# A change to a kernel

A Trainium2 kernel in raw Bass. Each change is traced through the code before it is run; then its result is given, and at the end why.

## The inputs

From the reference program:

~~~python
kernel_name = 'mk_macaron_d1_jaxref_r4_c71fda'
_drawn_inputs = setup_inputs
def setup_inputs(seed: int=0):
    np.random.seed(seed)
    _w = jnp.asarray
    def _L0_attn_setup():
        import jax, jax.numpy as jnp
        import numpy as np
        D_MODEL = 256
        key = jax.random.key(seed)
        kx, kq, kk, kv, ko = jax.random.split(key, 5)
        s = 1.0 / np.sqrt(D_MODEL)
        return {'x': jax.random.normal(kx, (4, 1024, D_MODEL), dtype=jnp.float32), 'W_q': jax.random.normal(kq, (D_MODEL, D_MODEL), dtype=jnp.float32) * s, 'W_k': jax.random.normal(kk, (D_MODEL, D_MODEL), dtype=jnp.float32) * s, 'W_v': jax.random.normal(kv, (D_MODEL, D_MODEL), dtype=jnp.float32) * s, 'W_o': jax.random.normal(ko, (D_MODEL, D_MODEL), dtype=jnp.float32) * s}
    _L0_attn_in = _L0_attn_setup()
    def _L0_ffn_setup():
        import jax, jax.numpy as jnp
        import numpy as np
        B, S, H, FF, E = (4, 1024, 256, 1024, 8)
        EPS = 1e-05
        key = jax.random.key(seed)
        ks = jax.random.split(key, 8)
        std = 0.02
        return {'x': jax.random.normal(ks[0], (B, S, H), jnp.float32), 'norm_weight': jnp.ones((H,), jnp.float32), 'router_w': jax.random.normal(ks[1], (E, H), jnp.float32) * std, 'router_b': jnp.zeros((E,), jnp.float32), 'fc1_w': jax.random.normal(ks[2], (E, FF, H), jnp.float32) * std, 'fc1_b': jnp.zeros((E, FF), jnp.float32), 'fc2_w': jax.random.normal(ks[3], (E, H, FF), jnp.float32) * std, 'fc2_b': jnp.zeros((E, H), jnp.float32)}
    _L0_ffn_in = _L0_ffn_setup()
    _d = {'L0_attn_x': _L0_attn_in['x'], 'L0_attn_W_q': _L0_attn_in['W_q'], 'L0_attn_W_k': _L0_attn_in['W_k'], 'L0_attn_W_v': _L0_attn_in['W_v'], 'L0_attn_W_o': _L0_attn_in['W_o'], 'L0_ffn_norm_weight': _L0_ffn_in['norm_weight'], 'L0_ffn_router_w': _L0_ffn_in['router_w'], 'L0_ffn_router_b': _L0_ffn_in['router_b'], 'L0_ffn_fc1_w': _L0_ffn_in['fc1_w'], 'L0_ffn_fc1_b': _L0_ffn_in['fc1_b'], 'L0_ffn_fc2_w': _L0_ffn_in['fc2_w'], 'L0_ffn_fc2_b': _L0_ffn_in['fc2_b']}
    _x0 = _d['L0_attn_x']
    _d['L0_attn_x'] = jax.random.normal(jax.random.fold_in(jax.random.key(seed), 1), (32, 512, 256), dtype=_x0.dtype)
    del _x0
    return _d
def setup_inputs(seed=0):
    import zlib
    import numpy as np
    out = dict(_drawn_inputs(seed))
    spreads = {'L0_ffn_norm_weight': (1.0, 0.2),
     'L0_ffn_router_b': (0.0, 0.525),
     'L0_ffn_fc1_b': (0.0, 0.276),
     'L0_ffn_fc2_b': (0.0, 0.1)}
    factors = {}
    for name, (base, spread) in spreads.items():
        noise = np.random.default_rng([zlib.crc32(name.encode()), seed]).standard_normal(out[name].shape)
        drawn = base * np.exp(spread * noise) if base else spread * noise
        out[name] = jnp.asarray(drawn.astype(out[name].dtype))
    for name, factor in factors.items():
        out[name] = (out[name] * factor).astype(out[name].dtype)
    return out
~~~

## The kernel

This version passes the check below. Parts that the changes do not touch are left out, as marked.

~~~python
from contextlib import ExitStack
import concourse.bass as bass
from concourse import mybir
from concourse.alu_op_type import AluOpType as ALU
F32 = mybir.dt.float32
F16 = mybir.dt.float16
BF16 = mybir.dt.bfloat16
I32 = mybir.dt.int32
U32 = mybir.dt.uint32
U8 = mybir.dt.uint8
I16 = mybir.dt.int16
ACT = mybir.ActivationFunctionType
# ... lines 13 to 15 left out
        self.engine, self.sem, self.n = engine, sem, 0
# ... lines 17 to 24 left out
def wait(engine, sem, value):
    if value > 0:
        engine.wait_ge(sem, value)
def macaron(nc, x, wq, wk, wv, wo, wo_t, norm_w, router_t, router_b, fc1_t, fc1_b, fc2_t, fc2_b, out):
    P = 128
    B, S, D = x.shape
    T = B * S
    NE, _, FF = fc1_t.shape
    CAP = T // NE
    NT = T // P
    KD = D // P
    KF = FF // P
    TG = S // P
    NG = T // S
    NC = CAP // S
    SLOTS = CAP // P
# ... lines 41 to 48 stand in the diff
    SEARCH = sum(ROUNDS)
    OPENS = (0, ROUNDS[0], ROUNDS[0] + ROUNDS[1])
    UNITS = [4.0 ** (n - 1 - i) for n in ROUNDS for i in range(n)]
# ... lines 52 to 58 stand in the diff
    LEAD = 7
    assert KD == 2 and TG == 4 and NC == 4 and PER * NE == P and NT == P
    xf = x.rearrange("b s d -> (b s) d")
# ... lines 62 to 70 left out
    with ctx:
        def sb(name, shape, dt, stack=ctx):
            return stack.enter_context(nc.sbuf_tensor(name, shape, dt))
        def sem(name):
            return ctx.enter_context(nc.semaphore(name))
        ident = sb("ident", [P, P], F32)
# ... lines 77 to 79 left out
        before = sb("before", [P, P], F32)
# ... lines 81 to 100 left out
        nw = sb("nw", [P, KD], F32)
        nws = sb("nws", [P, KD], F32)
        rb = sb("rb", [P, NE], F32)
        b1 = sb("b1", [P, NE, KF], F32)
# ... lines 105 to 117 left out
        zs = sb("zs", [P, WIDE + 2, TG], F32)
        r16 = sb("r16", [P, KD, 2, NE], F32)
        r16_h = sb("r16_h", [P, KD, 2, NE], F16)
# ... lines 121 to 133 stand in the diff
        gsum = sb("gsum", [P, NE // 2, P], F32, ffn)
        ginv = sb("ginv", [P, P], F32, ffn)
        counts = sb("counts", [P, NE, P], F16, ffn)
        first = sb("first", [P, NE, 1], F32, ffn)
        last_of = sb("last_of", [P, NE, 1], F32, ffn)
        tile_of = sb("tile_of", [P, SLOTS * P], F16, ffn)
        below = sb("below", [P, SLOTS * P], F16, ffn)
        seen = sb("seen", [P, NC, P], F16, ffn)
        found = sb("found", [P, SLOTS], F32, ffn)
        tally = sb("tally", [P, 3], F16, ffn)
        tok_f = sb("tok_f", [P, SLOTS], F32, ffn)
        tok = sb("tok", [P, 3, SLOTS], I32, ffn)
        gate_at = sb("gate_at", [P, 3, SLOTS], I32, ffn)
        weight = sb("weight", [P, 3, SLOTS], F32, ffn)
        p_r = sb("p_r", [P, NE, P], F32, ffn)
        above = sb("above", [P, NE, P], F32, ffn)
        equal = sb("equal", [P, NE, P], F32, ffn)
        scan = sb("scan", [P, NE, P], F32, ffn)
# ... lines 152 to 162 stand in the diff
        rowv = sb("rowv", [P, 2, P], F32, rout)
        thr = sb("thr", [P, 1], I32, rout)
        cand = sb("cand", [P, 3], F32, rout)
# ... lines 166 to 182 left out
        ffn.close()
# ... lines 184 to 209 left out
        def bank(i):
            return ps[i // 2][:, i % 2, :]
# ... lines 212 to 225 left out
        s_first = [sem(f"s_first{t}") for t in range(TG)]
        s_mask, s_gsum, s_ginv = sem("s_mask"), sem("s_gsum"), sem("s_ginv")
        s_gate, s_gate_d = sem("s_gate"), sem("s_gate_d")
        s_weight = [sem(f"s_weight{c}") for c in range(NC)]
# ... lines 230 to 245 stand in the diff
        s_u, s_uh, s_ul = sem("s_u"), sem("s_uh"), sem("s_ul")
        s_v, s_vh, s_vl = sem("s_v"), sem("s_vh"), sem("s_vl")
        s_zrh, s_zrl, s_zc = sem("s_zrh"), sem("s_zrl"), sem("s_zc")
# ... lines 249 to 252 left out
        def landed_rows(n):
            whole, layer = 16 * TG * (n // 2 + 1), n // (NC * NE)
            return whole - 16 * TG * (layer + 1) if n % 2 == 0 else whole
# ... lines 256 to 266 left out
        def flat(t):
            return t.rearrange("p a b -> p (a b)")
# ... lines 269 to 274 left out
        def _(sp):
            steps = Steps(sp, None)
            for dst, src in ((nw[:, :], norm_w), (rb[:, :], router_b.rearrange("(a e) -> a e", a=1).broadcast_to([P, NE])),
                             (b1[:, :, :], fc1_b),
                             (rw[:, :, :], router_t.rearrange("(k p) e -> p k e", p=P))):
                sp.dma_start(dst, src).then_inc(s_small, 16)
            def attention_weights():
                for dst, src in ((wst[:, 0], wq.rearrange("(k p) e -> p k e", p=P)),
# ... lines 283 to 286 left out
                    sp.dma_start(dst, src).then_inc(s_wst, 16)
            def scan_turns(i):
                for u in range(WIDE):
                    g = WIDE * i + u
                    wait(sp, s_z, g - WIDE + 1)
                    sp.dma_start(xin[:, u], packed(xf, g)).then_inc(s_in[u], 16)
                    if on(g - LEAD):
                        z_out(g - LEAD, (u - LEAD) % 2)
            def z_out(g, v):
                sp.wait_ge(s_z, g + 1)
                sp.dma_start(packed(z_d, g), zz[:, v]).then_inc(s_zst[v], 16)
# ... lines 298 to 302 left out
                z_out(g, g % 2)
            sp.dma_start(x1_d.rearrange("(a b) d -> a (b d)", b=8), xf.rearrange("(a b) d -> a (b d)", b=8)).then_inc(s_copy, 16)
            for u in range(2):
# ... lines 306 to 345 stand in the diff
                wait(sp, s_x2, TG * (c - WIDE + 1))
                sp.dma_start(xa[:, c % WIDE, :, 0:D], group(x1_d, c)).then_inc(s_in[c % WIDE], 16)
            def columns(dst, src, done):
                for t in range(TG):
                    sp.dma_start_transpose(dst[:, :, :, t * P:(t + 1) * P].rearrange("p h k s -> p (h k) s"),
                                           src[:, t].rearrange("p h d -> p (h d)")).then_inc(done, 16)
            def att_turn(c):
# ... lines 353 to 355 left out
                if on(r):
                    sp.wait_ge(s_x2, TG * (r + 1))
                    sp.dma_start(group(outf, r), x2[:, r % 2, :, 0:D]).then_inc(s_x2st[r % 2], 16)
                if on(r - 1):
                    sp.wait_ge(s_z2, r)
                    sp.dma_start(group(z_d, r - 1), z2[:, (r - 1) % 2]).then_inc(s_zst[(r - 1) % 2], 16)
                if on(z):
                    sp.wait_ge(s_zrl, z + 1)
                    wait(sp, s_s, TG * (z - 2))
                    columns(zc[:, z % 3], zr, s_zc)
# ... lines 366 to 369 left out
            for u in range(2):
                sp.wait_ge(s_x2st[u], 16 * (NG // 2))
                sp.wait_ge(s_zst[u], 16 * NG)
# ... lines 373 to 376 left out
        def _(pool):
# ... lines 378 to 412 left out
            def row_factors(at, n, zat, inverse=None):
# ... lines 414 to 421 left out
                return pool.tensor_tensor(zb[:, at:at + n, :], minus_m, zs[:, zat:zat + n, :], ALU.mult)
# ... lines 423 to 430 left out
            def gate_sums(layer):
                pool.wait_ge(s_mask, layer + 1)
                steps.link(pool.tensor_tensor(gate[:, :, :], equal[:, :, :], p_r[:, :, :], ALU.mult))
# ... lines 434 to 439 left out
            def gates(layer):
                pool.wait_ge(s_ginv, layer + 1)
                pool.tensor_tensor(gate[:, :, :], gate[:, :, :], ginv[:, :].unsqueeze(1).broadcast_to([P, NE, P]), ALU.mult).then_inc(s_gate, 1)
            def ffn_rows(layer, rows, acc):
                N0, E0 = layer * NC * NE, layer * NE
                LAST = NC * NE
# ... lines 446 to 452 stand in the diff
                        landed = s_first[t] if n == N0 else s_xe[n % 2]
                        pool.indirect_dma_start(xe[:, n % 2, t, :], None, rows,
                                                bass.IndirectOffsetOnAxis(ap=tok[:, E % 3, k:k + 1].bitcast(U32), axis=0)).then_inc(landed, 16)
                def weights(n):
                    E, c = divmod(n, NC)
                    pool.wait_ge(s_idx, n + 1)
# ... lines 459 to 464 left out
                def scatter(n):
                    E, c = divmod(n, NC)
                    for t in range(TG):
                        k = TG * c + t
                        if t == 0 or n >= N0 + LAST - 2:
                            pool.wait_ge(s_ys, TG * (n + 1) if n < N0 + LAST - 2 else TG * n + t + 1)
# ... lines 471 to 473 left out
                gather(N0)
                gather(N0 + 1)
                gather(N0 + 2)
# ... lines 477 to 502 left out
            def att_turn(c):
# ... lines 504 to 510 left out
                if on(z):
                    pool.wait_ge(s_zrh, z + 1)
                    pool.tensor_tensor(zr[:, :, 1, :], zz[:, z % 2], zr[:, :, 0, :], ALU.subtract).then_inc(s_zrl, 1)
# ... lines 514 to 524 left out
        def _(act):
            steps = Steps(act, s_act)
            def copy(dst, src, **kw):
                return act.activation(dst, src, ACT.Copy, **kw)
# ... lines 529 to 533 left out
            copy(nbias[:, 0:1], nws[:, 0:1]).then_inc(s_split, 1)
# ... lines 535 to 540 left out
            def th(g, u):
                for k in range(KD):
# ... lines 543 to 545 left out
                    copy(zt_h[:, u, k, :], ps[u][:, k, :]).then_inc(s_th, 1)
# ... lines 547 to 566 left out
            def route(layer):
# ... lines 568 to 570 left out
                octets = flat(ps[1][:, :, :]).bitcast(U8).rearrange("p (n four) -> p n four", four=4)
                act.wait_ge(s_pt, 2 * layer + 2)
                for i in range(SEARCH):
                    part = sum(i >= o for o in OPENS) - 1
                    key = top[:, :].bitcast(I16) if part == 0 else keys[part - 1][:, :]
# ... lines 576 to 578 left out
                    with nc.allow_low_precision(reason="sums of signs up to 1024 are exact in float16"):
                        act.activation(junk_a[:, :], key, ACT.Sign, bias=at[:, 2:3], scale=-1.0, accum_out=signs[:, 2:3])
                        act.activation(junk_b[:, :], key[:, SHARE:KEYS], ACT.Sign, bias=at[:, 1:2], scale=-1.0,
                                       accum_out=signs[:, 1:2]).then_inc(s_signs, 1)
                    if i < 2:
                        last = copy(byte[:, i, :], octets[:, :, 1 - i])
                    if i == 1:
                        last.then_inc(s_bytes, 1)
                    if i == 2:
                        copy(flat(p_r[:, :, :]), flat(ps[0][:, :, :])).then_inc(s_prr, 1)
# ... lines 589 to 623 stand in the diff
                    if t == 0:
                        act.wait_ge(s_weight[c], 16 * TG * (E + 1))
                        wait(act, s_sc[n % 2], 16 * TG * (n // 2))
# ... lines 627 to 653 stand in the diff
            def hi_half(ready, n, dst, done, k):
                act.wait_ge(ready, KD * n + (k + 1))
                copy(dst[:, k, :], bank(4 + k)).then_inc(done, 1)
            def v_hi(n, h):
                act.wait_ge(s_v, KD * n + (h + 1))
                copy(v_h[:, n % 2, 2 * h:2 * h + 2, 0:D], bank(4 + h).rearrange("p (t d) -> p t d", d=D)).then_inc(s_vh, 1)
            def v_router_hi(n):
# ... lines 661 to 663 left out
                copy(v_h[:, n % 2, :, D:D + NE], products[:, :, 1, :]).then_inc(s_vrh, 1)
            def pth(a, q):
                act.wait_ge(s_ptp, TG * a + (q + 1))
                wait(act, s_o, TG * a + (q - 1))
                copy(pt_h[:, q % 2, 0:P * (q + 1)], bank(6 + q % 2)[:, 0:P * (q + 1)]).then_inc(s_pth, 1)
            def rows(dst, src, at, zat, part):
                for t in part:
                    last = act.activation(dst[:, t, :], src[:, t, 0:D], ACT.Identity, bias=zb[:, at, t:t + 1], scale=zs[:, zat, t:t + 1])
                return last
            def att_turn(c):
                z, f, a, r = c - 1, c - 3, c - 4, c - 5
                def exponent(q):
# ... lines 676 to 679 left out
                    act.activation(pr[:, q, 0:P * (q + 1)], bank(q)[:, 0:P * (q + 1)], ACT.Exp,
                                   bias=nbias[:, q:q + 1], scale=SCORE, accum_out=rsum[:, a % 2, q:q + 1]).then_inc(s_prob, 1)
# ... lines 682 to 704 left out
                if on(z):
                    act.wait_ge(s_z, z + (NG + 1))
                    wait(act, s_zc, 16 * TG * z)
                    copy(zr[:, :, 0, :], zz[:, z % 2]).then_inc(s_zrh, 1)
# ... lines 709 to 723 left out
        def _(dve):
# ... lines 725 to 736 left out
            def attention_weights():
                dve.wait_ge(s_gmh, 1)
                for n, (lo, hi) in enumerate(((g_l, g_h), (m_l, m_h))):
                    for k in range(KD):
                        last = dve.scalar_tensor_tensor(lo[:, k, :], bank(4 + n)[:, k * D:(k + 1) * D], WS, hi[:, k, :],
                                                        ALU.mult, ALU.subtract)
                last.then_inc(s_rrd, 1)
            def router_columns(step):
                dve.wait_ge(s_rr, step)
                if step == 1:
                    for k in range(KD):
                        last = dve.scalar_tensor_tensor(r16[:, k, 0, :], bank(4)[:, 0:NE], -1.0 / D, rws[:, k, :], ALU.mult, ALU.add)
                elif step == 2:
                    last = dve.tensor_copy(wo_r[:, :, :], bank(4)[:, NE:NE + KD * NE].rearrange("p (k e) -> p k e", k=KD))
                else:
                    link(dve.tensor_copy(r16[:, :, 1, :], bank(4)[:, 4 * NE:4 * NE + KD * NE].rearrange("p (k e) -> p k e", k=KD)))
                    link(dve.tensor_copy(r16_h[:, :, :, :], r16[:, :, :, :]))
                    last = dve.tensor_tensor(r16_l[:, :, :, :], r16[:, :, :, :], r16_h[:, :, :, :], ALU.subtract)
# ... lines 755 to 763 left out
            def tl(g, u):
                for k in range(KD):
                    dve.wait_ge(s_th, KD * g + (k + 1))
                    dve.tensor_tensor(zt_l[:, u, k, :], ps[u][:, k, :], zt_h[:, u, k, :], ALU.subtract).then_inc(s_tl, 1)
            def group_logits(g, b, earlier=0):
                dve.wait_ge(s_lg, g + (earlier + 1))
                dve.scalar_tensor_tensor(logits[:, bass.ds(g * TG, TG), :], bank(b)[:, 0:TG * NE].rearrange("p (t e) -> p t e", t=TG), 1.0 / WS,
                                         rb[:, :].unsqueeze(1).broadcast_to([P, TG, NE]), ALU.mult, ALU.add).then_inc(s_lge, 1)
# ... lines 772 to 796 left out
            def route(layer):
# ... lines 798 to 804 left out
                dve.tensor_tensor(by_tile, by_tile, over_e(mx), ALU.subtract).then_inc(s_route, 1)
# ... lines 806 to 808 left out
                dve.tensor_tensor(by_tile, by_tile, over_e(inv), ALU.mult).then_inc(s_route, 1)
# ... lines 810 to 816 left out
                for part in range(3):
                    ranked = top[:, :].bitcast(I16) if part == 0 else key[:, :]
                    for i in range(ROUNDS[part]):
# ... lines 820 to 834 left out
                        else:
                            dve.scalar_tensor_tensor(cand[:, :], unit[:, rounds - 1, :], passed[:, :], next3[:, :],
                                                     ALU.mult, ALU.add).then_inc(s_cut, 1)
                            dve.wait_ge(s_cut, (SEARCH - 1) * layer + rounds)
                    if part < 2:
# ... lines 840 to 849 left out
                        dve.tensor_tensor(key[:, :], over, byte[:, part, :], ALU.add).then_inc(s_cut, 1)
# ... lines 851 to 855 left out
                dve.tensor_scalar(thr_m[:, :], ones[:, :], thr[:, :].bitcast(F32), None, ALU.mult).then_inc(s_route, 1)
# ... lines 857 to 860 left out
            def first_choice(layer):
                thr_0, lim_0, base_0 = thr_b[:, 0:1], lim[:, 0:1], base[:, 0:1]
                p_0, above_0, equal_0, scan_0 = (a[:, 0, :] for a in (p_r, above, equal, scan))
                with nc.allow_low_precision(reason="counts up to 128 are exact in float16"):
# ... lines 865 to 871 left out
                    dve.scalar_tensor_tensor(equal_0, scan_0, 1.0, above_0, ALU.mult, ALU.add, accum_out=tally[:, 2:3]).then_inc(s_aux, 1)
# ... lines 873 to 888 left out
            def choice_4(layer):
# ... lines 890 to 892 left out
                dve.tensor_tensor(n_equal[:, rest], scan[:, rest, P - 1], prev[:, rest], ALU.subtract).then_inc(s_aux, 1)
            def choice_5(layer):
                wait_tr(layer, 3)
                link(dve.tensor_scalar(need[:, rest], bank(0)[:, 1:NE], -1.0, float(CAP), ALU.mult, ALU.add))
                link(dve.tensor_tensor(lim[:, rest], need[:, rest], prev[:, rest], ALU.add))
                link(dve.tensor_tensor(scan[:, rest, :], scan[:, rest, :], wide(lim[:, rest]), ALU.is_le))
            def choice_6(layer):
                link(dve.tensor_tensor(scan[:, rest, :], scan[:, rest, :], equal[:, rest, :], ALU.mult))
                dve.tensor_tensor(equal[:, rest, :], scan[:, rest, :], above[:, rest, :], ALU.add).then_inc(s_mask, 1)
                dve.wait_ge(s_mask, layer + 1)
            def choice_7(layer):
                link(dve.tensor_tensor_scan(flat(scan[:, rest, :]), flat(equal[:, rest, :]), flat(equal[:, rest, :]), 0.0, ALU.add, ALU.bypass))
                link(dve.tensor_copy(prev[:, 2:NE], scan[:, 1:NE - 1, P - 1]))
                dve.tensor_tensor(n_mask[:, rest], scan[:, rest, P - 1], prev[:, rest], ALU.subtract).then_inc(s_aux, 1)
            def choice_8(layer):
# ... lines 908 to 911 left out
                link(dve.tensor_tensor(base[:, rest], at, prev[:, rest], ALU.subtract))
                link(dve.tensor_tensor(counts[:, rest, 0:P - 1], scan[:, rest, 0:P - 1],
                                       base[:, rest].unsqueeze(2).broadcast_to([P, NE - 1, P - 1]), ALU.add))
            def gate_scale(layer):
# ... lines 916 to 922 stand in the diff
                slots = slice(q0 * S, q1 * S)
                wait(dve, s_pick, NC * E)
                steps.done(dve.tensor_scalar(tile_of[:, slots], slot_row[:, slots], first[:, e, :], None, ALU.is_ge))
                link(dve.tensor_scalar(below[:, slots], slot_row[:, slots], last_of[:, e, :], None, ALU.is_lt))
                dve.tensor_tensor(tile_of[:, slots], tile_of[:, slots], below[:, slots], ALU.mult).then_inc(s_tiles, q1 - q0)
            def count_slots(e, E, q):
                dve.wait_ge(s_pick, NC * E + q + 1)
                for j in range(SLOTS // NC):
                    k = q * (SLOTS // NC) + j
                    steps.done(dve.tensor_scalar(seen[:, j, 0:P - 1], bank(6)[:, j * P:j * P + P - 1], slot_id[:, k:k + 1], 0.0,
                                                 ALU.is_le, ALU.add, accum_out=found[:, k:k + 1]))
                steps.sync()
                part = slice(q * (SLOTS // NC), (q + 1) * (SLOTS // NC))
                dve.tensor_tensor(tok_f[:, part], found[:, part], bank(6).rearrange("p (j n) -> p j n", n=P)[:, :, P - 1],
                                  ALU.add).then_inc(s_seen, 1)
                if q == 0:
                    for u in range(2):
                        wait(dve, s_sc[u], 16 * TG * (NC // 2) * (E - 2))
                    for c in range(NC):
                        wait(dve, s_weight[c], 16 * TG * (E - 2))
                dve.wait_ge(s_seen, NC * E + q + 1)
                dve.tensor_copy(tok[:, E % 3, part], tok_f[:, part])
                dve.tensor_scalar(gate_at[:, E % 3, part], tok_f[:, part], first_row[:, e, :], None, ALU.add).then_inc(s_idx, 1)
# ... lines 946 to 977 stand in the diff
                    if (m, t) == (0, 2):
                        choice_4(layer)
                    if (m, t) == (1, 0):
                        choice_5(layer)
                    if (m, t) == (1, 1):
                        choice_6(layer)
                        count_slots(0, E0, 3)
                    if (m, t) == (1, 2):
                        choice_7(layer)
                    if (m, t) == (1, 3):
                        choice_8(layer)
                        gate_scale(layer)
                        tiles(1, E0 + 1)
                    if m >= 2 and t % 2 == 1:
                        count_slots(1, E0 + 1, 2 * (m - 2) + t // 2)
# ... lines 993 to 1010 stand in the diff
                    more = ahead < E0 + NE
# ... lines 1012 to 1035 stand in the diff
            def lo_half(ready, n, dst, hi, done, k):
                dve.wait_ge(ready, KD * n + (k + 1))
                dve.tensor_tensor(dst[:, k, :], bank(4 + k), hi[:, k, :], ALU.subtract).then_inc(done, 1)
            def v_lo(n, h):
                dve.wait_ge(s_vh, KD * n + (h + 1))
                part = slice(2 * h, 2 * h + 2)
                dve.tensor_tensor(v_l[:, n % 2, part, 0:D], bank(4 + h).rearrange("p (t d) -> p t d", d=D), v_h[:, n % 2, part, 0:D],
                                  ALU.subtract).then_inc(s_vl, 1)
            def router_products(n):
# ... lines 1045 to 1047 left out
                dve.scalar_tensor_tensor(xa[:, n % WIDE, :, D:D + NE], products[:, :, 0, :], 1.0 / WS,
                                         sigma[:, n % WIDE, :].unsqueeze(2).broadcast_to([P, TG, NE]), ALU.mult, ALU.mult)
                dve.tensor_tensor(v_l[:, n % 2, :, D:D + NE], products[:, :, 1, :], v_h[:, n % 2, :, D:D + NE], ALU.subtract).then_inc(s_lge, 1)
            def ptl(a, q):
                dve.wait_ge(s_pth, TG * a + (q + 1))
                dve.tensor_tensor(pt_l[:, q % 2, 0:P * (q + 1)], bank(6 + q % 2)[:, 0:P * (q + 1)],
                                  pt_h[:, q % 2, 0:P * (q + 1)], ALU.subtract).then_inc(s_ptl, 1)
            def residual(a, q, v, ring):
# ... lines 1056 to 1064 left out
                dve.scalar_tensor_tensor(x2[:, v, q, :], bank(q)[:, 0:D + NE], rinv[:, q:q + 1], xa[:, ring, q, :],
                                         ALU.mult, ALU.add).then_inc(s_x2, 1)
            def att_turn(c):
                f, a, r = c - 3, c - 4, c - 5
                v, ring = a % 2, a % WIDE
                def biases(q):
# ... lines 1071 to 1074 left out
                    dve.tensor_scalar(nbias[:, q:q + 1], nmax[:, q:q + 1], SCORE, None, ALU.mult).then_inc(s_max, 1)
# ... lines 1076 to 1114 left out
        def _(pe):
            def split3(dst, lhs, rhs, first=True, last=True):
                (lh, ll), (rh, rl) = lhs, rhs
                pe.matmul(dst, lh, rh, start=first, stop=False)
                pe.matmul(dst, lh, rl, start=False, stop=False)
                return pe.matmul(dst, ll, rh, start=False, stop=last)
# ... lines 1121 to 1183 left out
            def route(layer):
# ... lines 1185 to 1188 left out
                for e in range(NE):
                    last = pe.transpose(ps[0][:, e // 4, (e % 4) * P:(e % 4 + 1) * P], logits[:, :, e], ident[:, :])
# ... lines 1191 to 1197 left out
                pe.transpose(bank(5)[:, 0:P], thr_m[:, :], ident[:, :]).then_inc(s_trp, 1)
# ... lines 1199 to 1208 left out
            def other_places(layer):
                pe.wait_ge(s_aux, 4 * layer + 4)
                pe.matmul(bank(0)[:, NE + 1:2 * NE], before[:, :], per_expert[:, 6, 1:NE], start=True, stop=True).then_inc(s_trp, 1)
# ... lines 1212 to 1240 stand in the diff
                    wait(pe, s_seen, NC * E + q)
                    for j in range(SLOTS // NC):
# ... lines 1243 to 1250 stand in the diff
                    for t in range(TG):
                        if m < LAST:
                            fc1(n, 2 * t)
# ... lines 1254 to 1259 stand in the diff
                            other_limits(layer)
                        if (m, t) == (1, 0):
                            pick(E0, 3)
                        if (m, t) == (1, 3):
                            other_places(layer)
                        if 2 <= m < NC and t % 2 == 0:
                            pick(E0 + 1, 2 * (m - 2) + t // 2)
            route(0)
            ffn(0)
            stage_end(pe, 2)
            def scores(a, v, q):
# ... lines 1271 to 1273 left out
                dst = bank(q)[:, 0:P * (q + 1)]
                for k in range(KD):
                    cols = slice(q * P, (q + 1) * P)
                    split3(dst, (u_h[:, k, cols], u_l[:, k, cols]),
# ... lines 1278 to 1287 left out
            def values(a, q):
# ... lines 1289 to 1292 left out
                for k in range(q + 1):
                    cols = slice(k * P, (k + 1) * P)
# ... lines 1295 to 1312 left out
            def v_part(f, h):
                pe.wait_ge(s_ul, KD * f + (h + 1))
                for t in (2 * h, 2 * h + 1):
                    for k in range(KD):
                        cols = slice(t * P, (t + 1) * P)
# ... lines 1318 to 1382 left out
~~~

## The check

Each version is built for the chip and then run in the instruction-level simulator with its race detector on. The run must end, and the outputs must be finite and agree with the reference within bounds. A version can fail by a data race, a semaphore race, a deadlock, NaN or inf, wrong values, a read of memory that it has not written, or a refusal by the build. The simulator fills memory that was never written with NaN and refuses most reads of bytes that still belong to an earlier tile.

## Change 1, to the kernel above

~~~diff
--- before.py
+++ after.py
@@ -41,8 +41,6 @@
     FC1 = (2, 3, 7)
     EPS = 1e-5
     WS = 64.0
-    HS = 16.0
-    YS = WS * HS
     SCORE = 1.0 / (D ** 0.5 * WS)
     BITS = 30
     ROUNDS = ((BITS - 16) // 2, 4, 4)
@@ -52,7 +50,6 @@
     MARK = 1024.0
     KEYS = T * NE // P
     SHARE = KEYS * 9 // 16
-    HF = 4
     PER = P // NE
     RING = 4
     WIDE = 8
@@ -121,13 +118,8 @@
         r16_l = sb("r16_l", [P, KD, 2, NE], F16)
         zb = sb("zb", [P, RING, TG], F32)
         ffn = ExitStack()
-        w1_st = sb("w1_st", [P, KD, FF], F32, ffn)
-        w2_st = sb("w2_st", [P, KF, D], F32, ffn)
-        b2_st = sb("b2_st", [P, D], F32, ffn)
-        w1_h = sb("w1_h", [P, 2, KD, FF], F16, ffn)
-        w1_l = sb("w1_l", [P, 2, KD, FF], F16, ffn)
-        w2_h = sb("w2_h", [P, 2, KF, D], F16, ffn)
-        w2_l = sb("w2_l", [P, 2, KF, D], F16, ffn)
+        w1 = sb("w1", [P, 2, KD, FF], F32, ffn)
+        w2 = sb("w2", [P, 2, KF, D], F32, ffn)
         b2_now = sb("b2_now", [P, 2, D], F32, ffn)
         yb = sb("yb", [P, 2, TG, D], F32, ffn)
         gate = sb("gate", [P, NE, P], F32, ffn)
@@ -152,11 +144,8 @@
         per_expert = sb("per_expert", [P, 8, NE], F32, ffn)
         shared = ExitStack()
         xe = sb("xe", [P, 2, TG, D], F32, shared)
-        xs = sb("xs", [P, TG, 2, D], F16, shared)
-        xt = sb("xt", [P, 2, 2, KD, S], F16, shared)
-        hf = sb("hf", [P, HF, S], F32, shared)
-        hid_h = sb("hid_h", [P, 2, KF, S], F16, shared)
-        hid_l = sb("hid_l", [P, 2, KF, S], F16, shared)
+        xt = sb("xt", [P, 2, KD, S], F32, shared)
+        hid = sb("hid", [P, 2, KF, S], F32, shared)
         ys = sb("ys", [P, 2, TG, D], F32, shared)
         shared.close()
         rout = ExitStack()
@@ -230,16 +219,16 @@
         s_bytes = sem("s_bytes")
         s_cut, s_signs = sem("s_cut"), sem("s_signs")
         s_exp, s_pt, s_route, s_prr, s_cnt, s_tot = (sem(n) for n in ("s_exp", "s_pt", "s_route", "s_prr", "s_cnt", "s_tot"))
-        s_w1d, s_w2d, s_b2d = sem("s_w1d"), sem("s_w2d"), sem("s_b2d")
-        s_w1h, s_w1, s_w2h, s_w2 = sem("s_w1h"), sem("s_w1"), sem("s_w2h"), sem("s_w2")
+        s_w1d = [sem("s_w1d0"), sem("s_w1d1")]
+        s_w2d = [sem("s_w2d0"), sem("s_w2d1")]
+        s_b2d = [sem("s_b2d0"), sem("s_b2d1")]
         s_xe = [sem("s_xe0"), sem("s_xe1")]
         s_sc = [sem("s_sc0"), sem("s_sc1")]
-        s_xt = [sem("s_xt0"), sem("s_xt1")]
-        s_xsh, s_xsl = sem("s_xsh"), sem("s_xsl")
-        s_h, s_gelu, s_hh, s_hl = sem("s_h"), sem("s_gelu"), sem("s_hh"), sem("s_hl")
+        s_xp, s_xta, s_xtd = sem("s_xp"), sem("s_xta"), sem("s_xtd")
+        s_h, s_gelu = sem("s_h"), sem("s_gelu")
         s_y, s_yb, s_ys = sem("s_y"), sem("s_yb"), sem("s_ys")
         s_tiles, s_pick, s_seen = sem("s_tiles"), sem("s_pick"), sem("s_seen")
-        s_idx, s_b2 = sem("s_idx"), sem("s_b2")
+        s_idx = sem("s_idx")
         s_s, s_max, s_prob = sem("s_s"), sem("s_max"), sem("s_prob")
         s_ptp, s_pth, s_ptl = sem("s_ptp"), sem("s_pth"), sem("s_ptl")
         s_o, s_x2 = sem("s_o"), sem("s_x2")
@@ -306,40 +295,24 @@
                 sp.wait_ge(s_zst[u], 16 * (NG // 2))
             stage_end(sp, 1)
             def ffn_loads(layer):
-                N0, E0 = layer * NC * NE, layer * NE
-                LAST = NC * NE
+                E0 = layer * NE
                 def w1_in(E):
-                    wait(sp, s_w1, KD * E)
-                    sp.dma_start(w1_st[:, :, :], fc1_t[E - E0].rearrange("(k p) f -> p k f", p=P)).then_inc(s_w1d, 16)
+                    wait(sp, s_h, KF * NC * (E - 1))
+                    sp.dma_start(w1[:, E % 2], fc1_t[E - E0].rearrange("(k p) f -> p k f", p=P)).then_inc(s_w1d[E % 2], 16)
                 def w2_in(E):
-                    wait(sp, s_w2, 4 * E)
-                    wait(sp, s_b2, E)
-                    sp.dma_start(w2_st[:, :, :], fc2_t[E - E0].rearrange("(k p) d -> p k d", p=P)).then_inc(s_w2d, 16)
-                    sp.dma_start(b2_st[:, :], fc2_b[E - E0].rearrange("(a d) -> a d", a=1).broadcast_to([P, D])).then_inc(s_b2d, 16)
-                def columns(n):
-                    wait(sp, s_h, KF * (n - 1))
-                    for t in range(TG):
-                        sp.wait_ge(s_xsl, TG * n + t + 1)
-                        sp.dma_start_transpose(xt[:, n % 2, :, :, t * P:(t + 1) * P].rearrange("p h k s -> p (h k) s"),
-                                               xs[:, t].rearrange("p h d -> p (h d)")).then_inc(s_xt[n % 2], 16)
+                    wait(sp, s_y, TG * NC * (E - 1))
+                    wait(sp, s_yb, TG * NC * (E - 1))
+                    sp.dma_start(w2[:, E % 2], fc2_t[E - E0].rearrange("(k p) d -> p k d", p=P)).then_inc(s_w2d[E % 2], 16)
+                    sp.dma_start(b2_now[:, E % 2], fc2_b[E - E0].rearrange("(a d) -> a d", a=1).broadcast_to([P, D])).then_inc(s_b2d[E % 2], 16)
                 w1_in(E0)
                 w2_in(E0)
-                columns(N0)
-                columns(N0 + 1)
                 w1_in(E0 + 1)
-                columns(N0 + 2)
+                w2_in(E0 + 1)
                 sp.wait_ge(s_gate, layer + 1)
                 sp.dma_start(gate_d.rearrange("(e t p) a -> t e (p a)", e=NE, p=P), gate[:, :, :]).then_inc(s_gate_d, 16)
-                w2_in(E0 + 1)
-                for m in range(1, LAST):
-                    n, ahead = N0 + m, (N0 + m) // NC + 2
-                    if 3 <= m + 1 < LAST:
-                        columns(n + 1)
-                    if ahead < E0 + NE:
-                        if n % NC == 2:
-                            w1_in(ahead)
-                        if n % NC == 3:
-                            w2_in(ahead)
+                for E in range(E0 + 2, E0 + NE):
+                    w1_in(E)
+                    w2_in(E)
             ffn_loads(0)
             stage_end(sp, 2)
             def x_in(c):
@@ -446,7 +419,7 @@
                 def gather(n):
                     E, c = divmod(n, NC)
                     pool.wait_ge(s_idx, n + 1)
-                    wait(pool, s_xsl, TG * (n - 1))
+                    wait(pool, s_xp, KD * (n - 1))
                     pool.sem_inc(s_passed[0], 1)
                     for t in range(TG):
                         k = TG * c + t
@@ -589,35 +562,16 @@
             def ffn(layer):
                 N0, E0 = layer * NC * NE, layer * NE
                 LAST = NC * NE
-                def rows_hi(n):
-                    if n > N0:
-                        act.wait_ge(s_xe[n % 2], landed_rows(n))
-                    wait(act, s_xt[(n - 1) % 2], 16 * TG * ((n - 1) // 2 + 1) if n > 0 else 0)
-                    for t in range(TG):
-                        if n == N0:
-                            act.wait_ge(s_first[t], 16 * (layer + 1))
-                        copy(xs[:, t, 0, :], xe[:, n % 2, t, :]).then_inc(s_xsh, 1)
+                def columns(n):
+                    act.wait_ge(s_xp, KD * n + (2 if n == N0 else 1))
+                    wait(act, s_h, KF * (n - 1))
+                    copy(xt[:, n % 2, 0, :], bank(1), scale=nw[:, 0:1]).then_inc(s_xta, 1)
                 def gelu(n, f):
                     e = n // NC - E0
                     if f == 0:
                         wait(act, s_y, TG * (n - 1))
                     act.wait_ge(s_h, KF * n + f + 1)
-                    wait(act, s_hl, KF * n + f - (HF - 1))
-                    act.activation(hf[:, f % HF, :], bank(FC1[f % 3]), ACT.Gelu, bias=b1[:, e, f:f + 1],
-                                   scale=1.0 / WS).then_inc(s_gelu, 1)
-                    act.wait_ge(s_gelu, KF * n + f + 1)
-                    copy(hid_h[:, n % 2, f, :], hf[:, f % HF, :], scale=HS).then_inc(s_hh, 1)
-                def w1_hi(E, k):
-                    if k == 0:
-                        act.wait_ge(s_w1d, 16 * (E + 1))
-                        wait(act, s_h, KF * NC * (E - 1))
-                    copy(w1_h[:, E % 2, k, :], w1_st[:, k, :], scale=nws[:, k:k + 1]).then_inc(s_w1h, 1)
-                def w2_hi(E, h):
-                    if h == 0:
-                        act.wait_ge(s_w2d, 16 * (E + 1))
-                        wait(act, s_y, TG * NC * (E - 1))
-                    part = slice(h * KF // 4, (h + 1) * KF // 4)
-                    copy(w2_h[:, E % 2, part, :], w2_st[:, part, :], scale=WS).then_inc(s_w2h, 1)
+                    act.activation(hid[:, n % 2, f, :], bank(FC1[f % 3]), ACT.Gelu, bias=b1[:, e, f:f + 1]).then_inc(s_gelu, 1)
                 def y_out(n, t):
                     E, c = divmod(n, NC)
                     k = TG * c + t
@@ -627,27 +581,17 @@
                     act.wait_ge(s_yb, TG * n + t + 1)
                     copy(ys[:, n % 2, t, :], yb[:, n % 2, t, :], scale=weight[:, E % 3, k:k + 1]).then_inc(s_ys, 1)
                 act.activation(warm[:, :], nws[:, 0:1], ACT.Gelu)
-                for k in range(KD):
-                    w1_hi(E0, k)
-                for h in range(4):
-                    w2_hi(E0, h)
-                rows_hi(N0)
+                columns(N0)
                 for m in range(LAST + 1):
                     n = N0 + m
-                    ahead, c = n // NC + 1, n % NC
                     for t in range(TG):
                         if m < LAST:
                             gelu(n, 2 * t)
                             gelu(n, 2 * t + 1)
                         for done, block in scaled(m, t):
                             y_out(N0 + done, block)
-                        if t == 0 and m + 1 < LAST:
-                            rows_hi(n + 1)
-                        if ahead < E0 + NE:
-                            if c == 1 and t % 2 == 1:
-                                w1_hi(ahead, t // 2)
-                            if c == 2:
-                                w2_hi(ahead, t)
+                        if t == 1 and m + 1 < LAST:
+                            columns(n + 1)
             route(0)
             ffn(0)
             stage_end(act, 2)
@@ -916,7 +860,7 @@
                 dve.wait_ge(s_gsum, layer + 1)
                 link(dve.tensor_scalar(ginv[:, :], gsum[:, 0, :], 1e-9, None, ALU.max))
                 link(dve.reciprocal(ginv[:, :], ginv[:, :]))
-                dve.tensor_scalar(ginv[:, :], ginv[:, :], 0.5 / YS, None, ALU.mult).then_inc(s_ginv, 1)
+                dve.tensor_scalar(ginv[:, :], ginv[:, :], 0.5, None, ALU.mult).then_inc(s_ginv, 1)
             def wait_tr(layer, k):
                 dve.wait_ge(s_trp, 5 * layer + k + 1)
             def tiles(e, E, q0=0, q1=NC):
@@ -946,32 +890,16 @@
             def ffn(layer):
                 N0, E0 = layer * NC * NE, layer * NE
                 LAST = NC * NE
-                def rows_lo(n, t0=0, t1=TG):
-                    for t in range(t0, t1):
-                        dve.wait_ge(s_xsh, TG * n + t + 1)
-                        dve.tensor_tensor(xs[:, t, 1, :], xe[:, n % 2, t, :], xs[:, t, 0, :], ALU.subtract).then_inc(s_xsl, 1)
-                def hidden_lo(n, f):
-                    dve.wait_ge(s_hh, KF * n + f + 1)
-                    dve.scalar_tensor_tensor(hid_l[:, n % 2, f, :], hf[:, f % HF, :], HS, hid_h[:, n % 2, f, :],
-                                             ALU.mult, ALU.subtract).then_inc(s_hl, 1)
-                def w1_lo(E, k):
-                    dve.wait_ge(s_w1h, KD * E + k + 1)
-                    dve.scalar_tensor_tensor(w1_l[:, E % 2, k, :], w1_st[:, k, :], nws[:, k:k + 1], w1_h[:, E % 2, k, :],
-                                             ALU.mult, ALU.subtract).then_inc(s_w1, 1)
-                def b2_rows(E):
-                    dve.wait_ge(s_b2d, 16 * (E + 1))
-                    dve.tensor_scalar(b2_now[:, E % 2], b2_st[:, :], YS, None, ALU.mult).then_inc(s_b2, 1)
+                def columns(n):
+                    dve.wait_ge(s_xp, KD * (n + 1))
+                    wait(dve, s_h, KF * (n - 1))
+                    dve.tensor_scalar(xt[:, n % 2, 1, :], bank(4 if n == N0 else 1), nw[:, 1:2], None, ALU.mult).then_inc(s_xtd, 1)
                 def y_bias(n, t):
                     dve.wait_ge(s_y, TG * n + t + 1)
                     wait(dve, s_ys, TG * (n - 2) + t + 1)
                     if n % NC == 0 and t == 0:
-                        dve.wait_ge(s_b2, n // NC + 1)
+                        dve.wait_ge(s_b2d[n // NC % 2], 16 * (n // NC // 2 + 1))
                     dve.tensor_tensor(yb[:, n % 2, t, :], bank(4 + t % 2)[:, 0:D], b2_now[:, n // NC % 2], ALU.add).then_inc(s_yb, 1)
-                def w2_lo(E, h):
-                    dve.wait_ge(s_w2h, 4 * E + h + 1)
-                    part = slice(h * KF // 4, (h + 1) * KF // 4)
-                    dve.scalar_tensor_tensor(flat(w2_l[:, E % 2, part, :]), flat(w2_st[:, part, :]), WS, flat(w2_h[:, E % 2, part, :]),
-                                             ALU.mult, ALU.subtract).then_inc(s_w2, 1)
                 def first_turns(m, t):
                     if (m, t) == (0, 0):
                         choice_3(layer)
@@ -993,18 +921,12 @@
                 first_choice(layer)
                 tiles(0, E0, 0, 1)
                 count_slots(0, E0, 0)
-                w1_lo(E0, 0)
                 tiles(0, E0, 1, NC)
                 count_slots(0, E0, 1)
-                rows_lo(N0, 0, 2)
-                w1_lo(E0, 1)
-                rows_lo(N0, 2, TG)
-                b2_rows(E0)
+                columns(N0)
                 choice_1(layer)
                 count_slots(0, E0, 2)
                 choice_2(layer)
-                for h in range(4):
-                    w2_lo(E0, h)
                 for m in range(LAST + 1):
                     n = N0 + m
                     ahead, c = n // NC + 1, n % NC
@@ -1012,24 +934,14 @@
                     if more and c == 0 and m > 0:
                         tiles(ahead - E0, ahead)
                     for t in range(TG):
-                        if m < LAST:
-                            hidden_lo(n, 2 * t)
-                            hidden_lo(n, 2 * t + 1)
                         if m >= 1:
                             y_bias(n - 1, t)
-                        if t == 0 and m + 1 < LAST:
-                            rows_lo(n + 1)
+                        if t == 2 and m + 1 < LAST:
+                            columns(n + 1)
                         if m < NC:
                             first_turns(m, t)
-                        if more:
-                            if m >= NC and c < 2 and t % 2 == 1:
-                                count_slots(ahead - E0, ahead, 2 * c + t // 2)
-                            if c == 2 and t < 2:
-                                w1_lo(ahead, t)
-                            if c == 2 and t == 3:
-                                b2_rows(ahead)
-                            if c == 3:
-                                w2_lo(ahead, t)
+                        if more and m >= NC and c < 2 and t % 2 == 1:
+                            count_slots(ahead - E0, ahead, 2 * c + t // 2)
             route(0)
             ffn(0)
             stage_end(dve, 2)
@@ -1212,29 +1124,46 @@
             def ffn(layer):
                 N0, E0 = layer * NC * NE, layer * NE
                 LAST = NC * NE
+                def turn_block(n, k, t):
+                    return pe.transpose(bank(4 if n == N0 and k == 1 else 1)[:, t * P:(t + 1) * P], xe[:, n % 2, t, k * P:(k + 1) * P], ident[:, :])
+                def first_columns():
+                    for t in range(TG):
+                        pe.wait_ge(s_first[t], 16 * (layer + 1))
+                        for k in range(KD):
+                            last = turn_block(N0, k, t)
+                    last.then_inc(s_xp, KD)
+                def columns(n, k):
+                    if k == 0:
+                        pe.wait_ge(s_xe[n % 2], landed_rows(n))
+                        pe.wait_ge(s_xta, n)
+                        pe.wait_ge(s_xtd, n)
+                    else:
+                        pe.wait_ge(s_xta, n + 1)
+                    for t in range(TG):
+                        last = turn_block(n, k, t)
+                    last.then_inc(s_xp, 1)
                 def fc1(n, f):
                     E = n // NC
                     if f == 0:
-                        pe.wait_ge(s_xt[n % 2], 16 * TG * (n // 2 + 1))
+                        pe.wait_ge(s_xta, n + 1)
+                        pe.wait_ge(s_xtd, n + 1)
                         if n % NC == 0:
-                            pe.wait_ge(s_w1, KD * (E + 1))
+                            pe.wait_ge(s_w1d[E % 2], 16 * (E // 2 + 1))
                     wait(pe, s_gelu, KF * n + (f - 2 if f > 2 else (-1, 0, -2)[f]))
                     for k in range(KD):
-                        last = split3(bank(FC1[f % 3]), (w1_h[:, E % 2, k, f * P:(f + 1) * P], w1_l[:, E % 2, k, f * P:(f + 1) * P]),
-                                      (xt[:, n % 2, 0, k, :], xt[:, n % 2, 1, k, :]), k == 0, k == KD - 1)
+                        last = pe.matmul(bank(FC1[f % 3]), w1[:, E % 2, k, f * P:(f + 1) * P], xt[:, n % 2, k, :],
+                                         start=(k == 0), stop=(k == KD - 1))
                     last.then_inc(s_h, 1)
                 def fc2(n, t):
                     E = n // NC
                     if t == 0:
-                        pe.wait_ge(s_hl, KF * (n + 1))
+                        pe.wait_ge(s_gelu, KF * (n + 1))
                         if n % NC == 0:
-                            pe.wait_ge(s_w2, 4 * (E + 1))
+                            pe.wait_ge(s_w2d[E % 2], 16 * (E // 2 + 1))
                     wait(pe, s_yb, TG * n + t - 1)
-                    dst = bank(4 + t % 2)[:, 0:D]
                     for f in range(KF):
-                        cols = slice(t * P, (t + 1) * P)
-                        last = split3(dst, (hid_h[:, n % 2, f, cols], hid_l[:, n % 2, f, cols]), (w2_h[:, E % 2, f, :], w2_l[:, E % 2, f, :]),
-                                      f == 0, f == KF - 1)
+                        last = pe.matmul(bank(4 + t % 2)[:, 0:D], hid[:, n % 2, f, t * P:(t + 1) * P], w2[:, E % 2, f, :],
+                                         start=(f == 0), stop=(f == KF - 1))
                     last.then_inc(s_y, 1)
                 def pick(E, q):
                     pe.wait_ge(s_tiles, NC * E + q + 1)
@@ -1243,8 +1172,10 @@
                         k = q * (SLOTS // NC) + j
                         last = pe.matmul(bank(6)[:, j * P:(j + 1) * P], tile_of[:, k * P:(k + 1) * P], counts[:, E % NE, :], start=True, stop=True)
                     last.then_inc(s_pick, 1)
-                for q in range(3):
+                for q in range(2):
                     pick(E0, q)
+                first_columns()
+                pick(E0, 2)
                 for m in range(LAST + 1):
                     n = N0 + m
                     ahead, c = n // NC + 1, n % NC
@@ -1254,6 +1185,8 @@
                             fc1(n, 2 * t + 1)
                         if m >= 1:
                             fc2(n - 1, t)
+                        if 1 <= t <= 2 and m + 1 < LAST:
+                            columns(n + 1, t - 1)
                         if NC <= m and ahead < E0 + NE and c < 2 and t % 2 == 0:
                             pick(ahead, 2 * c + t // 2)
                         if (m, t) == (0, 3):
~~~

### Trace

1. The hunks, in order.
 - Constants: `HS`, `YS` and `HF` go; `WS` stays.
 - SBUF: the staging and half-precision weights become `w1`, `w2` in F32. `xs`, `hf`, `hid_h`, `hid_l` go; `xt` and `hid` become F32.
 - Semaphores: `s_w1d`, `s_w2d`, `s_b2d` become pairs by expert parity. `s_xp`, `s_xta`, `s_xtd` are new.
 - sp: direct double-buffered loads, no transposing DMAs.
 - pool: `gather` waits on `s_xp`.
 - act: `columns` reads bank 1 and `gelu` writes `hid`.
 - dve: `ginv` takes 0.5; `columns` reads bank 4 or 1; the `lo` halves go.
 - pe: F32 transposes into banks 1 and 4, plain F32 matmuls, and `first_columns` between picks 1 and 2.

2. Space, per partition. Old weights: 8+8+1+8+8+8+8 = 49 KiB; new: 16+16 = 32 KiB. Old `shared`: 8+4+8+8+16+16+8 = 68 KiB; new: 8+8+32+8 = 56 KiB. Both shrink.
 `rout` lies over `shared`. `xe` keeps its place, and `xt` is written only after `s_xp`, which follows a gather that needed `s_idx`, so routing has produced its threshold by then. The `rout` declarations are partly left out, so no finer overlap can be checked.

3. Arithmetic. Before, `nws` scaled the weights and gelu used `1.0 / WS`. Now `nw[:, 0:1]` and `nw[:, 1:2]` scale xt rows k=0 and k=1, and gelu has no scale. A transposed block k puts feature kP+p on partition p, matching `"(k p) f -> p k f"` in `w1`. The hidden factor HS and weight factor WS are gone from fc2, b2 is added without YS, and the gate uses 0.5 in place of `0.5 / YS`. All factors cancel. Could a left-out line name `YS` or a removed semaphore? No printed remaining line does.

4. Operand legality. `pe.transpose` takes F32 `xe` and F32 `ident` into an F32 bank, four blocks of 128 columns, exactly 2 KiB. fc1 streams 512 columns into one bank; fc2 streams 256. Both operands of each matmul are F32. Act and dve read PSUM and write F32 SBUF with `[P, 1]` scalars. The `nw` DMA lands on `s_small` in stage 1; its wait is left out, but `nws`, already used there, presumably comes from it, and `stage_end` separates the stages.

5. Weights by hand. E=0 and E=1: waits at or below zero, so both halves load at once into distinct bytes. pe waits `s_w1d[0]` 16 for n=0 and `s_w1d[1]` 16 for n=4.
 E=2: `w1_in` waits `s_h` 8·4·1 = 32, all of n=0..3, the readers of `w1[:, 0]`; pe wants `s_w1d[0]` 32 at n=8.
 E=7: waits `s_h` 192, through expert 5; pe wants `s_w1d[1]` 64.
 `w2_in(2)` waits `s_y` 16 and `s_yb` 16, so fc2 and `y_bias` of expert 0 are finished. `y_bias` waits `s_b2d` for itself. Each increment on a parity semaphore is behind consumption of its predecessor, so two DMAs never fill one count together.

6. Do the sp waits form a cycle? `s_gate` depends on dve `gate_scale` at (1,3) and on pool, with experts 0 and 1 already loaded. `w1_in(2)` is released at m=3 and needed at m=8; `w2_in(2)` at m=4, needed at m=9. `w1_in(3)` is released at m=7, needed at m=12. No circle.

7. Bank 1 in steady state, n=1. `columns(1, 0)` waits `s_xta` 1 and `s_xtd` 1, writes, and `s_xp` becomes 3. Act waits 2·1+1 = 3, reads, `s_xta` = 2. pe k=1 waits `s_xta` 2, writes, `s_xp` = 4; dve waits 4 and reads, `s_xtd` = 2. n=2 k=0 then waits both at 2. At n=31, k=0 needs 31 and 31, and dve waits 64. Act and dve never read bank 1 together, which matters because the Trainium skill's PSUM page makes even two reads of one bank and quadrant a collision.

8. First chunk. `last.then_inc(s_xp, KD)` raises 0 to 2 on the last transpose; matmuls complete in program order. Act waits 2 and reads bank 1; dve waits 2 and reads bank 4, a different bank. Is bank 4 reused too early? `fc2(0, 0)` comes after `fc1(0, 0)`, which waits `s_xtd` 1. Bank 1's older content is the `ps[0]` half copied to `p_r` by act; `first_columns` waits `s_first`, behind pool, `s_idx` and dve's use of `p_r`. Printed later choices read bank 0. The bodies of `choice_1` to `choice_3` are left out.

9. Startup order. dve: count 0, tiles, count 1, `columns(N0)`. pe: picks 0 and 1, then `first_columns`, needing only gather(0) and `s_idx` 1. dve then runs count 2, which needs pick 2; pe issues that after `first_columns`, with tiles 3 and `s_seen` 2 already given. Ordered.

10. Gathers. `gather(2)` waits `s_xp` 2: `xe[:, 0]` is consumed. `gather(3)` waits 4, chunk 1 consumed. pe waits `landed_rows(1)` = 64, `landed_rows(2)` = 128-64 = 64, `landed_rows(3)` = 128. A refill of a slot follows pe's own wait and its transposes, so its count is not mixed.

11. Buffers. `xt` chunk n waits `s_h` 8(n-1), which covers fc1 of n-2, in both writers. `hid` waits `s_y` 4(n-1), covering fc2 of n-2. fc2 waits `s_gelu` 8(n+1). fc1 bank reuse: f=0 waits 8n-1, the gelu of f=6; f=1 waits 8n, f=7; f=2 waits 8n-2, f=5; f=5 waits 8n+3, f=2. `yb` waits `s_ys`, and fc2 banks wait `s_yb`.

12. Turn m by hand. pe t=1: fc1 2 and 3, fc2(n-1,1), `columns(n+1,0)`. Act t=1: gelu 2 and 3, y_outs, `columns(n+1)`. pe t=2: fc1 4 and 5 need gelu up to f=2, given; then fc2(n-1,2) and k=1 needing act. dve t=2: `y_bias(n-1,2)`, then columns. At (0,2) dve passes columns(1) before `choice_4`, while `pe`'s `other_limits` is placed after pe's t=2 columns. (1,2) precedes `other_places` the same way. At m=31 no columns; at m=32 pe runs only fc2.

13. Can pe's new block on `s_xe` close a circle with pool? Formerly act stopped for the same rows at (m,0), and dve too, so the gather could need nothing later than y_outs of (m,0). Now both reach further before stopping. `s_xp` for chunk x-2 arrives at turn x-3, t=2, slightly later than `s_xsl` did. A circle could arise if pool held behind `gather(x)` a scatter that turn x-3 awaits before its columns. Pool's loop and `scaled` are left out, so this remains the residual risk; three gathers of lead make it unlikely.

14. Weighing. No certain fault appears. The riskiest new access is dve's read of bank 1 against act's read and pe's rewrite. It is closed by `pe.wait_ge(s_xta, n + 1)` for k=1 and the pair `pe.wait_ge(s_xta, n)`, `pe.wait_ge(s_xtd, n)` for k=0. A deadlock through the unseen pool order ranks next. The forecast is a pass.

Verdict before the run: it passes the check (chance of passing: 85 in 100).

### Result

The version passed the check. It also gave the right result on a Trainium2 chip.

## Why change 1 passed

A near version failed with a semaphore race:

~~~text
SemaphoreRace: PE (I-15365) waits for semaphore $156 s_w1d >= 16, which can be met by SP (I-186) (incremented it to 16) and also by SP (I-189) (incremented it to 32): on hardware the wait may pass after either.
~~~

From that version to this one:

~~~diff
--- before.py
+++ after.py
@@ -220,5 +220,7 @@
         s_cut, s_signs = sem("s_cut"), sem("s_signs")
         s_exp, s_pt, s_route, s_prr, s_cnt, s_tot = (sem(n) for n in ("s_exp", "s_pt", "s_route", "s_prr", "s_cnt", "s_tot"))
-        s_w1d, s_w2d, s_b2d = sem("s_w1d"), sem("s_w2d"), sem("s_b2d")
+        s_w1d = [sem("s_w1d0"), sem("s_w1d1")]
+        s_w2d = [sem("s_w2d0"), sem("s_w2d1")]
+        s_b2d = [sem("s_b2d0"), sem("s_b2d1")]
         s_xe = [sem("s_xe0"), sem("s_xe1")]
         s_sc = [sem("s_sc0"), sem("s_sc1")]
@@ -297,10 +299,10 @@
                 def w1_in(E):
                     wait(sp, s_h, KF * NC * (E - 1))
-                    sp.dma_start(w1[:, E % 2], fc1_t[E - E0].rearrange("(k p) f -> p k f", p=P)).then_inc(s_w1d, 16)
+                    sp.dma_start(w1[:, E % 2], fc1_t[E - E0].rearrange("(k p) f -> p k f", p=P)).then_inc(s_w1d[E % 2], 16)
                 def w2_in(E):
                     wait(sp, s_y, TG * NC * (E - 1))
                     wait(sp, s_yb, TG * NC * (E - 1))
-                    sp.dma_start(w2[:, E % 2], fc2_t[E - E0].rearrange("(k p) d -> p k d", p=P)).then_inc(s_w2d, 16)
-                    sp.dma_start(b2_now[:, E % 2], fc2_b[E - E0].rearrange("(a d) -> a d", a=1).broadcast_to([P, D])).then_inc(s_b2d, 16)
+                    sp.dma_start(w2[:, E % 2], fc2_t[E - E0].rearrange("(k p) d -> p k d", p=P)).then_inc(s_w2d[E % 2], 16)
+                    sp.dma_start(b2_now[:, E % 2], fc2_b[E - E0].rearrange("(a d) -> a d", a=1).broadcast_to([P, D])).then_inc(s_b2d[E % 2], 16)
                 w1_in(E0)
                 w2_in(E0)
@@ -897,5 +899,5 @@
                     wait(dve, s_ys, TG * (n - 2) + t + 1)
                     if n % NC == 0 and t == 0:
-                        dve.wait_ge(s_b2d, 16 * (n // NC + 1))
+                        dve.wait_ge(s_b2d[n // NC % 2], 16 * (n // NC // 2 + 1))
                     dve.tensor_tensor(yb[:, n % 2, t, :], bank(4 + t % 2)[:, 0:D], b2_now[:, n // NC % 2], ALU.add).then_inc(s_yb, 1)
                 def first_turns(m, t):
@@ -1147,5 +1149,5 @@
                         pe.wait_ge(s_xtd, n + 1)
                         if n % NC == 0:
-                            pe.wait_ge(s_w1d, 16 * (E + 1))
+                            pe.wait_ge(s_w1d[E % 2], 16 * (E // 2 + 1))
                     wait(pe, s_gelu, KF * n + (f - 2 if f > 2 else (-1, 0, -2)[f]))
                     for k in range(KD):
@@ -1158,5 +1160,5 @@
                         pe.wait_ge(s_gelu, KF * (n + 1))
                         if n % NC == 0:
-                            pe.wait_ge(s_w2d, 16 * (E + 1))
+                            pe.wait_ge(s_w2d[E % 2], 16 * (E // 2 + 1))
                     wait(pe, s_yb, TG * n + t - 1)
                     for f in range(KF):
~~~

The easiest break was in the new double-buffered loads. `w1_in(E0)` and `w1_in(E0 + 1)` have waits of -32 and 0, so `wait` emits nothing and both DMAs are in flight at once.

In the near version both raised one `s_w1d`. The message says PE's wait for 16 can be met by SP I-186 or by SP I-189. These are likely the loads of experts 0 and 1, and the wait likely the one before the first `fc1`. The DMA page gives the harm: two DMAs in flight on one semaphore can fill a count together, so 16 need not mean that the first has landed.

Here `.then_inc(s_w1d[E % 2], 16)` and `pe.wait_ge(s_w1d[E % 2], 16 * (E // 2 + 1))` give each slot its own count. Within one parity, `wait(sp, s_h, KF * NC * (E - 1))` holds expert 2 until `s_h` is 32. That follows all `fc1` of expert 0, and so PE's own wait for 16. Expert 7 is held at 192, and PE then asks for 64.

`s_w2d` and `s_b2d` are split the same way, and their reloads wait for `s_y` and `s_yb` at 16 for expert 2. The message names only `s_w1d`; the other two, left shared, are not run alone.

The trace in hindsight. The forecast was right. Step 5 decided it: both first loads start at once, and each later increment on a parity semaphore follows the consumer's wait on the one before. That is the near version's fault, closed by the right lines. Step 14 instead ranked bank 1 as the riskiest access; step 7 had closed that with correct counts (3, 4, 31 and 64).



Step 4 guessed at the wait for `nw`. Steps 2 and 8 rested on left-out lines of `rout` and `choice_1` to `choice_3`. Step 13 called a circle through the pool loop unlikely without seeing `scaled` or that loop. The simulator pass settles these for this version and inputs, and the chip gave the right result.

To carry over. When staging buffers become double-buffered DMA targets whose first two loads start with no wait between them, check that each slot has its own completion semaphore, and that each reload is issued only after the consumer has waited for that slot's earlier load.
